# A change to a kernel

A Trainium2 kernel in raw Bass. Each change is traced through the code before it is run; then its result is given, and at the end why.

## The inputs

From the reference program:

~~~python
kernel_name = 'mk_conv_seq_d2_conv_nchw256_r4_c5ac1e'
~~~

The reference program's inputs, by name, type and shape:

~~~text
x: float32 [4, 64, 16, 16]
L0_conv_gamma: float32 [64]
L0_conv_beta: float32 [64]
L0_conv_w_qkv: float32 [192, 64]
L0_conv_w_proj: float32 [64, 64]
L0_conv_b_proj: float32 [64]
L1_conv_norm_g: float32 [64]
L1_conv_norm_b: float32 [64]
L1_conv_in_w: float32 [196, 64]
L1_conv_conv_w: float32 [128, 4]
L1_conv_conv_b: float32 [128]
L1_conv_dt_bias: float32 [4]
L1_conv_A_log: float32 [4]
L1_conv_Dp: float32 [4]
L1_conv_rms_w: float32 [64]
L1_conv_out_w: float32 [64, 64]
L1_conv_se1_w: float32 [16, 64]
L1_conv_se1_b: float32 [16]
L1_conv_se2_w: float32 [64, 16]
L1_conv_se2_b: float32 [64]
~~~

## The kernel

This version passes the check below. Parts that the changes do not touch are left out, as marked.

~~~python
import concourse.bass as bass
from concourse import mybir
from contextlib import ExitStack
import math
B, C, N = 4, 64, 256
BP = 2
PAIRS = B // BP
T = 128
NT = N // T
K = NT * BP
GROUP = C // 8
NH, HD, DS = 4, 16, 32
TAPS = 4
HID = C // 4
# ... lines 15 to 20 stand in the diff
L_CONVW, L_DTB, L_ALOG, L_INW, L_WZDT = 8, 12, 16, 20, 84
L_OUTW, L_OUTWT, L_SE1T, L_SE2T = 152, 280, 408, 424
L_COLS = 552
# ... lines 24 to 30 left out
def attention_mamba_kernel(nc: bass.Bass, x: bass.AP, early: bass.AP, late: bass.AP, out: bass.AP):
# ... lines 32 to 34 left out
    AX = mybir.AxisListType
    ART = artanh_coefficients(4)
    x_v = x.rearrange("(p b) c h w -> p (b c) (h w)", b=BP)
    out_v = out.rearrange("(p b) c h w -> p (b c) (h w)", b=BP)
    ctx = ExitStack()
# ... lines 40 to 45 stand in the diff
        pe_ = sb("params_early", [128, E_COLS])
        pl = sb("params_late", [128, L_COLS])
        ident = sb("ident", [128, 128])
        group_mean = sb("group_mean", [128, 128])
        after = sb("after", [128, 128])
        upto = sb("upto", [128, 128])
        minus_half = sb("minus_half", [128, 4])
        mix = sb("mix", [128, 2, 128])
        conv_in = sb("conv_in", [128, TAPS, C])
        conv_w = sb("conv_w", [128, 2, 128])
        diag_d = sb("diag_d", [C, C])
# ... lines 57 to 72 stand in the diff
        xT = sb("xT", [128, PAIRS, K, C])
        neg_max = sb("neg_max", [128, PAIRS, BP, NT])
        prob = sb("prob", [128, PAIRS, BP, NT, N])
        probT = sb("probT", [128, PAIRS, BP, NT, N])
# ... lines 77 to 79 left out
        hT = sb("hT", [128, PAIRS, N])
# ... lines 81 to 91 left out
        zg = sb("zg", [128, PAIRS, K, C])
# ... lines 93 to 102 left out
        am = sb("am", [128, PAIRS, K, NH, T])
        decay = sb("decay", [128, PAIRS, K, NH, T])
        gm = sb("gm", [128, PAIRS, K, T])
        att = sb("att", [128, PAIRS, K, NH, T])
# ... lines 107 to 111 left out
        yc = sb("yc", [128, PAIRS, BP, C])
        ys = sb("ys", [128, PAIRS, BP, C])
        y2 = sb("y2", [128, PAIRS, K, C])
        ysq = sb("ysq", [128, PAIRS, K, C])
        yss = sb("yss", [128, PAIRS, K])
        yve = sb("yve", [128, PAIRS, K])
# ... lines 118 to 130 stand in the diff
        ps_probT = [bank[3], bank[4]]
        ps_y = bank[5]
        ps_uT = bank[6]
        ps_conv = bank[7]
# ... lines 135 to 142 stand in the diff
        ps_se = bank[0]
        s_x = [sem(f"s_x{p}") for p in range(PAIRS)]
# ... lines 145 to 153 stand in the diff
        s_probT0, s_probT1 = sem("s_probT0"), sem("s_probT1")
        s_y, s_yread, s_h, s_hTp, s_hT = sem("s_y"), sem("s_yread"), sem("s_h"), sem("s_hTp"), sem("s_hT")
        s_lve, s_lrs, s_u, s_uTp = sem("s_lve"), sem("s_lrs"), sem("s_u"), sem("s_uTp")
        s_uclo, s_uchi = sem("s_uclo"), sem("s_uchi")
        s_convin, s_wconvp, s_wconv, s_se1p, s_se1 = (sem("s_convin"), sem("s_wconvp"), sem("s_wconv"),
                                                      sem("s_se1p"), sem("s_se1"))
        s_aexp, s_nega, s_diag, s_half = sem("s_aexp"), sem("s_nega"), sem("s_diag"), sem("s_half")
        s_conv, s_half_v, s_half_t, s_s, s_cs = (sem("s_conv"), sem("s_half_v"), sem("s_half_t"),
                                                 sem("s_s"), sem("s_cs"))
        s_zdt, s_zt, s_zg, s_dx = sem("s_zdt"), sem("s_zt"), sem("s_zg"), sem("s_dx")
        s_dn, s_de, s_dt, s_a = sem("s_dn"), sem("s_de"), sem("s_dt"), sem("s_a")
        s_am, s_S, s_decay = sem("s_am"), sem("s_S"), sem("s_decay")
        s_sT, s_dtx, s_bT, s_G, s_gm, s_att = (sem("s_sT"), sem("s_dtx"), sem("s_bT"), sem("s_G"),
                                               sem("s_gm"), sem("s_att"))
        s_wdtx, s_statep, s_state, s_carryp, s_carry = (sem("s_wdtx"), sem("s_statep"), sem("s_state"),
                                                        sem("s_carryp"), sem("s_carry"))
        s_inter, s_ys, s_yc, s_y2 = sem("s_inter"), sem("s_ys"), sem("s_yc"), sem("s_y2")
        s_yve, s_yrs, s_y3, s_y3Tp, s_y3T = sem("s_yve"), sem("s_yrs"), sem("s_y3"), sem("s_y3Tp"), sem("s_y3T")
        s_outp, s_hidp, s_hid, s_gatep, s_gatet = (sem("s_outp"), sem("s_hidp"), sem("s_hid"),
                                                   sem("s_gatep"), sem("s_gatet"))
        s_res = sem("s_res")
        s_vec, s_act = sem("s_vec"), sem("s_act")
        s_bn = sem("s_bn")
        block = ctx.enter_context(nc.Block())
        @block.sync
        def _(sync):
            sync.dma_start(xc[:, 0, :], x_v[0]).then_inc(s_x[0], 16)
            sync.dma_start(pe_[:, :], early).then_inc(s_early, 16)
            for p in range(PAIRS):
                sync.wait_ge(s_res, p + 1)
                sync.dma_start(out_v[p], res[:, p, :]).then_inc(s_out, 16)
            sync.wait_ge(s_out, 16 * PAIRS)
        @block.gpsimd
        def _(pool):
# ... lines 188 to 193 stand in the diff
            nc.gpsimd.memset(mix[:, :, :], 0.0).then_inc(s_zero, 1)
            pool.wait_ge(s_zero, 4)
            gv = group_mean[:, :].rearrange("c (g j) -> c g j", j=GROUP)
            gpat = [[-GROUP, 128 // GROUP], [0, GROUP]]
            mark(gv, 0.0, True, ALU.is_ge, 0, gpat, 1).then_inc(s_group, 1)
            pool.wait_ge(s_group, 1)
            nc.gpsimd.affine_select(out=gv, in_=gv, compare_op=ALU.is_ge, fill=0.0, base=GROUP - 1,
                                    pattern=[[GROUP, 128 // GROUP], [0, GROUP]],
# ... lines 202 to 209 stand in the diff
            nc.gpsimd.memset(uc[:, :, :, 0:TAPS - 1], 0.0).then_inc(s_zero, 1)
            nc.gpsimd.memset(vals[:, :, :, C:C + 1], 1.0).then_inc(s_zero, 1)
            pool.wait_ge(s_zero, 9)
            nc.gpsimd.affine_select(out=after[:, :], in_=after[:, :], compare_op=ALU.is_gt, fill=0.0, base=0,
# ... lines 214 to 219 stand in the diff
                    .then_inc(s_lrs, 1)
            def masked_decay(p):
                pool.wait_ge(s_a, p + 1)
                for k in range(K):
                    nc.gpsimd.affine_select(
# ... lines 225 to 240 stand in the diff
            def link(ins):
                done[0] += 1
                ins.then_inc(s_act, 1)
                act.wait_ge(s_act, done[0])
            act.dma_start(xc[:, 1, :], x_v[1]).then_inc(s_x[1], 16)
            act.dma_start(pl[:, :], late).then_inc(s_late, 16)
            act.wait_ge(s_mixp, 1)
            act.wait_ge(s_zero, 4)
            mp = ps_setup[:, 0:2 * C].rearrange("p (m c) -> p m c", m=2)
            for b in range(BP):
                nc.scalar.activation(mix[C * b:C * b + C, :, C * b:C * b + C], mp[C * b:C * b + C, :, :],
                                     ACT.Copy).then_inc(s_mix, 1)
            act.wait_ge(s_late, 16)
# ... lines 254 to 259 stand in the diff
                    .then_inc(s_keys, 1)
                act.wait_ge(s_valsp, p + 1)
                nc.scalar.activation(vals[:, p, :, 0:C],
                                     ps_proj[:, N:2 * N].rearrange("p (k c) -> p k c", k=K), ACT.Copy)\
                    .then_inc(s_vals, 1)
            def softmax(p, b):
                act.wait_ge(s_max, BP * p + b + 1)
                for i in range(NT):
                    nc.scalar.activation(prob[:, p, b, i, :], ps_score[b][:, N * i:N * i + N], ACT.Exp,
                                         bias=neg_max[:, p, b, i:i + 1]).then_inc(s_prob, 1)
            def probT_copy(p):
                act.wait_ge(s_probTp, BP * p + 2)
                nc.scalar.activation(probT[:, p, 1, :, :].rearrange("p i n -> p (i n)"), ps_probT[1][:, :],
                                     ACT.Copy).then_inc(s_probT1, 1)
            def h_copy(p):
                act.wait_ge(s_hTp, p + 1)
                nc.scalar.activation(hT[:, p, :], ps_y[:, 0:N], ACT.Copy).then_inc(s_hT, 1)
            def layer_affine(p):
                if p == 0:
                    act.wait_ge(s_zero, 8)
                act.wait_ge(s_uTp, p + 1)
                nc.scalar.activation(uc[0:C, p, :, TAPS - 1:TAPS - 1 + N],
                                     ps_uT[0:C, :].rearrange("p (b n) -> p b n", b=BP), ACT.Identity,
                                     scale=pl[0:C, L_NG:L_NG + 1], bias=pl[0:C, L_NB:L_NB + 1])\
                    .then_inc(s_uclo, 1)
            def gate_tanh(p):
                act.wait_ge(s_zdt, p + 1)
                act.wait_ge(s_dx, p + 1)
                nc.scalar.activation(zt[:, p, :, :],
                                     ps_zdt[:, 0:K * ZD].rearrange("p (k z) -> p k z", k=K)[:, :, 0:C],
# ... lines 290 to 296 stand in the diff
                                     scale=0.5, bias=half_bias[:, 0:1]).then_inc(s_half_t, 1)
                nc.scalar.activation(half_v[:, p, :, :].rearrange("p b n -> p (b n)"), cv, ACT.Identity,
                                     scale=0.5, bias=half_bias[:, 0:1]).then_inc(s_half_v, 1)
            def dt_exp(p):
                act.wait_ge(s_dn, p + 1)
# ... lines 302 to 308 stand in the diff
                nc.scalar.activation(state[C:C + DS, p, :, :].rearrange("p b c -> p (b c)"),
# ... lines 310 to 327 stand in the diff
            softmax(0, 1)
            probT_copy(0)
# ... lines 330 to 337 stand in the diff
            h_copy(1)
            layer_affine(1)
            for k in range(K):
                decays(0, k)
            dt_exp(1)
# ... lines 343 to 354 stand in the diff
            done = [0]
            def link(ins):
                done[0] += 1
                ins.then_inc(s_vec, 1)
                dve.wait_ge(s_vec, done[0])
            for p in range(PAIRS):
                dve.wait_ge(s_x[p], 16)
                nc.vector.bn_stats(gst[:, p, :], xc[:, p, :]).then_inc(s_vec, 1)
                done[0] += 1
            for p in range(PAIRS):
                dve.wait_ge(s_vec, p + 1)
                last = nc.vector.bn_aggr(gmv[:, p, :], gst[:, p, :])
# ... lines 367 to 392 stand in the diff
                    pe_[:, E_BPROJ:E_BPROJ + C].unsqueeze(1).to_broadcast([128, K, C]), ALU.add)\
                    .then_inc(s_xT, 1)
            def row_max(p, b):
                dve.wait_ge(s_score, NT * (BP * p + b) + NT)
                nc.vector.tensor_reduce(neg_max[:, p, b, :], ps_score[b][:, :].rearrange("p (i m) -> p i m", i=NT),
                                        AX.X, ALU.max, negate=True).then_inc(s_max, 1)
            def probT_copy(p):
                dve.wait_ge(s_probTp, BP * p + 1)
                nc.vector.tensor_copy(probT[:, p, 0, :, :].rearrange("p i n -> p (i n)"), ps_probT[0][:, :])\
                    .then_inc(s_probT0, 1)
            def residual(p):
                dve.wait_ge(s_y, p + 1)
                yv = ps_y[:, 0:K * (C + 1)].rearrange("p (k c) -> p k c", k=K)
                link(nc.vector.reciprocal(rden[:, p, :], yv[:, :, C]))
                nc.vector.tensor_tensor(ynorm[:, p, :, :], yv[:, :, 0:C],
                                        rden[:, p, :].unsqueeze(2).to_broadcast([128, K, C]), ALU.mult)\
                    .then_inc(s_yread, 1)
                dve.wait_ge(s_yread, p + 1)
                dve.wait_ge(s_xT, PAIRS)
                nc.vector.tensor_tensor(h[:, p, :, :], ynorm[:, p, :, :], xT[:, p, :, :], ALU.add)\
                    .then_inc(s_h, 1)
            def layer_norm(p):
                dve.wait_ge(s_h, p + 1)
                for k in range(K):
                    nc.vector.bn_stats(lst[:, p, k, :], h[:, p, k, :]).then_inc(s_bn, 1)
                for k in range(K):
                    dve.wait_ge(s_bn, 2 * K * p + k + 1)
                    nc.vector.bn_aggr(lmv[:, p, k, :], lst[:, p, k, :]).then_inc(s_bn, 1)
                dve.wait_ge(s_bn, 2 * K * (p + 1))
                nc.vector.tensor_scalar(lve[:, p, :], lmv[:, p, :, 1], EPS, None, ALU.add).then_inc(s_lve, 1)
            def layer_scale(p):
                dve.wait_ge(s_lrs, p + 1)
                for k in range(K):
                    nc.vector.tensor_scalar(u[:, p, k, :, :],
                                            h[:, p, k, :].unsqueeze(1).to_broadcast([128, 2, C]), lmv[:, p, k, 0:1],
                                            lrs[:, p, k:k + 1], ALU.subtract, ALU.mult).then_inc(s_u, 1)
            def layer_affine(p):
                if p == 0:
                    dve.wait_ge(s_zero, 8)
                dve.wait_ge(s_uTp, p + 1)
                nc.vector.tensor_scalar(uc[C:2 * C, p, :, TAPS - 2:TAPS - 2 + N],
# ... lines 434 to 440 stand in the diff
                    conv_in[:, :, :], pl[:, L_INW:L_INW + C].unsqueeze(1).to_broadcast([128, TAPS, C]),
                    pl[:, L_CONVW:L_CONVW + TAPS].unsqueeze(2).to_broadcast([128, TAPS, C]), ALU.mult)\
# ... lines 443 to 448 stand in the diff
                dve.wait_ge(s_zero, 9)
                for b in range(BP):
                    nc.vector.tensor_copy(se1[C * b:C * b + C, HID * b:HID * b + HID],
                                          ps_setup[C * b:C * b + C, 256:256 + HID]).then_inc(s_se1, 1)
            def dt_argument(p):
                dve.wait_ge(s_zdt, p + 1)
                zv = ps_zdt[:, 0:K * ZD].rearrange("p (k z) -> p k z", k=K)
                nc.vector.tensor_tensor(dx[:, p, :, :], zv[:, :, C:ZD],
                                        pl[:, L_DTB:L_DTB + NH].unsqueeze(1).to_broadcast([128, K, NH]),
                                        ALU.add).then_inc(s_dx, 1)
# ... lines 459 to 505 left out
            def mask_products(p):
# ... lines 507 to 509 left out
                nc.vector.tensor_tensor(gm[:, p, :, :], ps_G[:, :].rearrange("p (k t) -> p k t", k=K),
                                        upto[:, :].unsqueeze(1).to_broadcast([128, K, T]), ALU.mult)\
                    .then_inc(s_gm, 1)
                dve.wait_ge(s_gm, p + 1)
            def weigh(p, k):
                dve.wait_ge(s_decay, K * p + k + 1)
                nc.vector.tensor_tensor(att[:, p, k, :, :], decay[:, p, k, :, :],
                                        gm[:, p, k, :].unsqueeze(1).to_broadcast([128, NH, T]), ALU.mult)\
                    .then_inc(s_att, 1)
            def state_inputs(p):
                dve.wait_ge(s_decay, K * p + BP)
                dve.wait_ge(s_dtx, p + 1)
                nc.vector.tensor_tensor(
                    wdtx[:, p, :, :].rearrange("p b (h d) -> p b h d", h=NH),
# ... lines 524 to 609 stand in the diff
                for i in range(NT):
# ... lines 611 to 623 stand in the diff
                pe.wait_ge(s_keys, p + 1)
                for i in range(NT):
                    last = mm(ps_proj[:, N + T * i:N + T * i + T], xn[:, p, T * i:T * i + T], mix[:, 1, :],
                              start=True, stop=True)
                last.then_inc(s_valsp, 1)
            def scores(p, b):
                pe.wait_ge(s_keys, p + 1)
                if p > 0:
                    pe.wait_ge(s_prob, NT * (b + 1))
                for i in range(NT):
                    mm(ps_score[b][:, N * i:N * i + N], xn[C * b:C * b + C, p, T * i:T * i + T],
                       keys[C * b:C * b + C, p, :], start=True, stop=True).then_inc(s_score, 1)
            def transpose_prob(p, b):
                if p > 0:
                    pe.wait_ge([s_probT0, s_probT1][b], p)
                for i in range(NT):
                    pe.wait_ge(s_prob, NT * (BP * p + b) + i + 1)
                    for j in range(NT):
                        last = nc.tensor.transpose(ps_probT[b][:, N * j + T * i:N * j + T * i + T],
                                                   prob[:, p, b, i, T * j:T * j + T], ident[:, :])
                last.then_inc(s_probTp, 1)
            def attend(p, b):
                if b == 0:
# ... lines 647 to 652 stand in the diff
                for i in range(NT):
                    k = BP * i + b
                    for j in range(NT):
                        last = mm(ps_y[:, (C + 1) * k:(C + 1) * (k + 1)], probT[:, p, b, j, T * i:T * i + T],
                                  vals[:, p, BP * j + b, :], start=(j == 0), stop=(j == NT - 1))
                if b == BP - 1:
                    last.then_inc(s_y, 1)
            def transpose_h(p):
                pe.wait_ge(s_h, p + 1)
                for i in range(NT):
                    last = nc.tensor.transpose(ps_y[:, T * i:T * i + T],
                                               h[:, p, BP * i:BP * i + BP, :].rearrange("p b c -> p (b c)"),
                                               ident[:, :])
# ... lines 666 to 672 stand in the diff
                                        ident[:, :])
                mm(ps_setup[:, 256:256 + HID], pl[0:C, L_OUTW:L_OUTW + 2 * C], pl[0:C, L_SE1T:L_SE1T + HID],
                   start=True, stop=True).then_inc(s_wconvp, 1)
            def transpose_u(p):
                if p == 0:
                    pe.wait_ge(s_xT, PAIRS)
                else:
                    pe.wait_ge(s_bT, p)
                for k in range(K):
                    i, b = divmod(k, BP)
                    pe.wait_ge(s_u, K * p + k + 1)
                    last = nc.tensor.transpose(ps_uT[:, N * b + T * i:N * b + T * i + T],
                                               u[:, p, k, :, :].rearrange("p j c -> p (j c)"),
                                               ident[:, :])
                last.then_inc(s_uTp, 1)
            def gate_dt(p):
                pe.wait_ge(s_uclo, p + 1)
                if p == 0:
                    pe.wait_ge(s_vals, PAIRS)
                else:
                    pe.wait_ge(s_zg, p)
                for k in range(K):
                    i, b = divmod(k, BP)
                    at = TAPS - 1 + T * i
                    last = mm(ps_zdt[:, ZD * k:ZD * k + ZD], uc[0:C, p, b, at:at + T],
                              pl[0:C, L_WZDT:L_WZDT + ZD], start=True, stop=True)
                last.then_inc(s_zdt, 1)
# ... lines 700 to 711 left out
            def transpose_s(p):
# ... lines 713 to 721 left out
                last.then_inc(s_sT, 1)
            def products(p):
                pe.wait_ge(s_cs, p + 1)
                for k in range(K):
                    i, b = divmod(k, BP)
                    last = mm(ps_G[:, T * k:T * k + T], s[C:C + DS, p, b, T * i:T * i + T],
                              cs[C:C + DS, p, b, T * i:T * i + T], start=True, stop=True)
                last.then_inc(s_G, 1)
            def segment_sums(p, k):
                if p == 0 and k == 0:
                    pe.wait_ge(s_masks, 1)
# ... lines 733 to 742 stand in the diff
                pe.wait_ge(s_wdtx, p + 1)
                for b in range(BP):
                    mm(ps_mid[C:C + DS, C * b:C * b + C], bT[:, p, b, :], wdtx[:, p, b, :],
                       start=True, stop=True)
                if p == 0:
                    pe.wait_ge(s_masks, 2)
                mm(ps_mid[:, 256:256 + BP * NH], upto[:, :], a[:, p, BP:K, :].rearrange("p b h -> p (b h)"),
                   start=True, stop=True).then_inc(s_statep, 1)
            def carried(p):
                pe.wait_ge(s_state, p + 1)
                pe.wait_ge(s_carry, p + 1)
                for b in range(BP):
                    last = mm(ps_mid[:, 128 + C * b:128 + C * b + C], cs[C:C + DS, p, b, T:2 * T],
                              state[C:C + DS, p, b, :], start=True, stop=True)
                last.then_inc(s_inter, 1)
            def chunk_output(p, k):
                i, b = divmod(k, BP)
                if k == 0:
# ... lines 761 to 795 stand in the diff
                mm(ps_se[:, 1:2], pl[0:BP * HID, L_SE2T:L_SE2T + 128], hidden[:, p:p + 1],
                   start=True, stop=True).then_inc(s_gatep, 1)
            project(0)
            scores(0, 0)
# ... lines 800 to 807 stand in the diff
            attend(0, 1)
# ... lines 809 to 844 stand in the diff
    import concourse.bacc as bacc
# ... lines 846 to 888 left out
~~~

## The check

Each version is built for the chip and then run in the instruction-level simulator with its race detector on. The run must end, and the outputs must be finite and agree with the reference within bounds. A version can fail by a data race, a semaphore race, a deadlock, NaN or inf, wrong values, a read of memory that it has not written, or a refusal by the build. The simulator fills memory that was never written with NaN and refuses most reads of bytes that still belong to an earlier tile. The race detector takes semaphore waits and drains, with what follows from them, as order. Queue order serves between TensorE's matmuls and transposes, except in the row-tile case below; on another engine it does not order a compute instruction's write after an earlier compute instruction's read, whatever the distance. It also counts as data races, when nothing orders them, two engines on one PSUM bank and 32-partition quadrant, reads included; two matmuls from different row tiles of one tiling mode into one bank and quadrant; and two Pool instructions in which different Q7 cores both read or both write the same 16 partitions, the cores being counted from each operand's start partition. A wait on an engine's compute instruction covers its earlier compute instructions. Most reads of SBUF or PSUM bytes last written under another tensor's name are refused, padding included.

## Change 1, to the kernel above

~~~diff
--- before.py
+++ after.py
@@ -15,6 +15,7 @@
 ZD = C + NH
 UP = N + TAPS
 EPS = 1e-5
+WARM = {"start": 3584, "group": 1536}
 E_GAMMA, E_BETA, E_WQ, E_WK, E_WV, E_WPT, E_BPROJ = 0, 1, 2, 66, 194, 322, 386
 E_COLS = 450
 L_NG, L_NB, L_RMS, L_D, L_CONVB, L_SE2B, L_SE1B = 0, 1, 2, 3, 4, 5, 6
@@ -40,6 +41,7 @@
     with ctx:
         def sb(name, shape):
             return ctx.enter_context(nc.sbuf_tensor(name, shape, fp32))
+        busy = ctx.enter_context(nc.sbuf_tensor("busy", [128, 512], mybir.dt.bfloat16))
         def sem(name):
             return ctx.enter_context(nc.semaphore(name))
         xc = sb("xc", [128, PAIRS, N])
@@ -57,16 +59,16 @@
         se1 = sb("se1", [128, BP * HID])
         neg_a = sb("neg_a", [128, NH])
         half_bias = sb("half_bias", [128, 2])
+        half_rms = sb("half_rms", [128, 1])
         gst = sb("gst", [128, PAIRS, 6])
         gmv = sb("gmv", [128, PAIRS, 2])
-        gmq = sb("gmq", [128, 2, PAIRS])
         gsq = sb("gsq", [128, PAIRS])
-        gg = sb("gg", [128, 2, PAIRS])
+        gg = sb("gg", [128, PAIRS, 2])
+        ggsq = sb("ggsq", [128, PAIRS])
         gve = sb("gve", [128, PAIRS])
         grs = sb("grs", [128, PAIRS])
         gscale = sb("gscale", [128, PAIRS])
-        gms = sb("gms", [128, PAIRS])
-        gshift = sb("gshift", [128, PAIRS])
+        xm = sb("xm", [128, PAIRS, N])
         xn = sb("xn", [128, PAIRS, N])
         keys = sb("keys", [128, PAIRS, N])
         vals = sb("vals", [128, PAIRS, K, C + 1])
@@ -118,13 +120,14 @@
         yrs = sb("yrs", [128, PAIRS, K])
         y3 = sb("y3", [128, PAIRS, K, C])
         y3T = sb("y3T", [128, PAIRS, N])
-        ysum = sb("ysum", [128, PAIRS])
+        ysum = sb("ysum", [128, PAIRS, NT])
         hidden = sb("hidden", [BP * HID, PAIRS])
         gate_t = sb("gate_t", [128, PAIRS])
-        gate = sb("gate", [128, PAIRS])
+        base = sb("base", [128, PAIRS, N])
         res = sb("res", [128, PAIRS, N])
         bank = [ctx.enter_context(nc.psum_tensor(f"bank{i}", [128, 512], fp32)) for i in range(8)]
         ps_setup = bank[7]
+        ps_group = bank[5]
         ps_xT = bank[6]
         ps_proj = bank[0]
         ps_score = [bank[1], bank[2]]
@@ -135,8 +138,8 @@
         ps_zdt = bank[0]
         ps_sT = bank[6]
         ps_G = bank[7]
-        ps_S = [bank[1], bank[2], bank[3], bank[4]]
-        ps_ys = bank[5]
+        ps_S = [bank[1], bank[2], bank[3]]
+        ps_ys = [bank[5], bank[4]]
         ps_mid = bank[6]
         ps_y3T = bank[7]
         ps_out = bank[7]
@@ -145,9 +148,10 @@
         s_early, s_late, s_out = sem("s_early"), sem("s_late"), sem("s_out")
         s_zero, s_ident, s_group, s_masks = sem("s_zero"), sem("s_ident"), sem("s_group"), sem("s_masks")
         s_mixp, s_mix = sem("s_mixp"), sem("s_mix")
-        s_gmq, s_gg, s_gve, s_grs = sem("s_gmq"), sem("s_gg"), sem("s_gve"), sem("s_grs")
-        s_ggread = sem("s_ggread")
-        s_gshift, s_xn = sem("s_gshift"), sem("s_xn")
+        s_gsq, s_gg, s_gve, s_grs = sem("s_gsq"), sem("s_gg"), sem("s_gve"), sem("s_grs")
+        s_gread, s_gscale, s_xm, s_xn0, s_xn1 = (sem("s_gread"), sem("s_gscale"), sem("s_xm"), sem("s_xn0"),
+                                                 sem("s_xn1"))
+        s_busy = sem("s_busy")
         s_xTp, s_xT = sem("s_xTp"), sem("s_xT")
         s_keysp, s_valsp, s_keys, s_vals = sem("s_keysp"), sem("s_valsp"), sem("s_keys"), sem("s_vals")
         s_score, s_max, s_prob, s_probTp = sem("s_score"), sem("s_max"), sem("s_prob"), sem("s_probTp")
@@ -188,6 +192,7 @@
             def mark(ap, value, keep, compare, base, pattern, channel):
                 return nc.gpsimd.affine_select(out=ap, in_=ap, compare_op=compare, fill=value, base=base,
                                                pattern=pattern, channel_multiplier=channel)
+            nc.gpsimd.memset(busy[:, :], 0.0).then_inc(s_busy, 1)
             nc.gpsimd.memset(group_mean[:, :], 1.0 / GROUP).then_inc(s_zero, 1)
             nc.gpsimd.memset(ident[:, :], 0.0).then_inc(s_zero, 1)
             nc.gpsimd.memset(minus_half[:, :], -0.5).then_inc(s_zero, 1)
@@ -202,8 +207,6 @@
                                     channel_multiplier=-1).then_inc(s_group, 1)
             nc.gpsimd.affine_select(out=ident[:, :], in_=ident[:, :], compare_op=ALU.not_equal, fill=1.0,
                                     base=0, pattern=[[-1, 128]], channel_multiplier=1).then_inc(s_ident, 1)
-            pool.wait_ge(s_gve, 1)
-            nc.gpsimd.tensor_tensor(grs[:, :], gve[:, :], minus_half[:, 0:PAIRS], ALU.pow).then_inc(s_grs, 1)
             nc.gpsimd.memset(after[:, :], 1.0).then_inc(s_zero, 1)
             nc.gpsimd.memset(upto[:, :], 1.0).then_inc(s_zero, 1)
             nc.gpsimd.memset(se1[:, :], 0.0).then_inc(s_zero, 1)
@@ -214,6 +217,8 @@
                                     pattern=[[-1, 128]], channel_multiplier=1).then_inc(s_masks, 1)
             nc.gpsimd.affine_select(out=upto[:, :], in_=upto[:, :], compare_op=ALU.is_ge, fill=0.0, base=0,
                                     pattern=[[1, 128]], channel_multiplier=-1).then_inc(s_masks, 1)
+            pool.wait_ge(s_gve, 1)
+            nc.gpsimd.tensor_tensor(grs[:, :], gve[:, :], minus_half[:, 0:PAIRS], ALU.pow).then_inc(s_grs, 1)
             def layer_rstd(p):
                 pool.wait_ge(s_lve, p + 1)
                 nc.gpsimd.tensor_tensor(lrs[:, p, :], lve[:, p, :], minus_half[:, 0:K], ALU.pow)\
@@ -225,16 +230,18 @@
                         out=am[:, p, k, :, :], in_=a[:, p, k, :].unsqueeze(2).to_broadcast([128, NH, T]),
                         compare_op=ALU.is_ge, fill=0.0, base=0, pattern=[[0, NH], [1, T]],
                         channel_multiplier=-1).then_inc(s_am, 1)
-            def rms_rstd(p):
-                pool.wait_ge(s_yve, p + 1)
-                nc.gpsimd.tensor_tensor(yrs[:, p, :], yve[:, p, :], minus_half[:, 0:K], ALU.pow)\
-                    .then_inc(s_yrs, 1)
+            def rms_rstd(p, i):
+                pool.wait_ge(s_yve, NT * p + i + 1)
+                nc.gpsimd.tensor_tensor(yrs[:, p, BP * i:BP * i + BP], yve[:, p, BP * i:BP * i + BP],
+                                        minus_half[:, 0:BP], ALU.pow).then_inc(s_yrs, 1)
             layer_rstd(0)
             layer_rstd(1)
             masked_decay(0)
+            rms_rstd(0, 0)
+            rms_rstd(0, 1)
             masked_decay(1)
-            rms_rstd(0)
-            rms_rstd(1)
+            rms_rstd(1, 0)
+            rms_rstd(1, 1)
         @block.scalar
         def _(act):
             done = [0]
@@ -254,6 +261,12 @@
             link(nc.scalar.activation(neg_a[:, :], pl[:, L_ALOG:L_ALOG + NH], ACT.Exp))
             nc.scalar.mul(neg_a[:, :], neg_a[:, :], -1.0).then_inc(s_nega, 1)
             nc.scalar.mul(half_bias[:, :], pl[:, L_CONVB:L_CONVB + 2], 0.5).then_inc(s_half, 1)
+            nc.scalar.mul(half_rms[:, :], pl[:, L_RMS:L_RMS + 1], 0.5).then_inc(s_half, 1)
+            def group_norm(p):
+                act.wait_ge(s_gscale, 1)
+                act.wait_ge(s_xm, 1)
+                nc.scalar.activation(xn[:, p, :], xm[:, p, :], ACT.Identity, scale=gscale[:, p:p + 1],
+                                     bias=pe_[:, E_BETA:E_BETA + 1]).then_inc(s_xn1, 1)
             def keys_values(p):
                 act.wait_ge(s_keysp, p + 1)
                 nc.scalar.activation(keys[:, p, :], ps_proj[:, 0:N], ACT.Copy, scale=C ** -0.5)\
@@ -290,7 +303,7 @@
                                      ACT.Tanh, scale=0.5).then_inc(s_zt, 1)
             def conv_silu(p):
                 if p == 0:
-                    act.wait_ge(s_half, 1)
+                    act.wait_ge(s_half, 2)
                 act.wait_ge(s_conv, p + 1)
                 cv = ps_conv[:, :]
                 nc.scalar.activation(half_t[:, p, :, :].rearrange("p b n -> p (b n)"), cv, ACT.Tanh,
@@ -302,7 +315,8 @@
                 nc.scalar.activation(de[:, p, :], dn[:, p, :], ACT.Exp).then_inc(s_de, 1)
             def decays(p, k):
                 act.wait_ge(s_S, K * p + k + 1)
-                nc.scalar.activation(decay[:, p, k, :, :].rearrange("p h t -> p (h t)"), ps_S[k][:, :],
+                nc.scalar.activation(decay[:, p, k, :, :].rearrange("p h t -> p (h t)"),
+                                     ps_S[(K * p + k) % len(ps_S)][:, :],
                                      ACT.Exp).then_inc(s_decay, 1)
             def chunk_state(p):
                 act.wait_ge(s_statep, p + 1)
@@ -310,18 +324,18 @@
                                      ps_mid[C:C + DS, 0:BP * C], ACT.Copy).then_inc(s_state, 1)
                 nc.scalar.activation(carry[:, p, :, :].rearrange("p b h -> p (b h)"),
                                      ps_mid[:, 256:256 + BP * NH], ACT.Exp).then_inc(s_carry, 1)
-            def rms_weight(p):
-                act.wait_ge(s_y3Tp, p + 1)
-                nc.scalar.activation(y3T[:, p, :], ps_y3T[:, 0:N], ACT.Copy,
-                                     scale=pl[:, L_RMS:L_RMS + 1], accum_out=ysum[:, p:p + 1])\
-                    .then_inc(s_y3T, 1)
+            def rms_weight(p, i):
+                act.wait_ge(s_y3Tp, NT * p + i + 1)
+                nc.scalar.activation(y3T[:, p, T * i:T * i + T], ps_y3T[:, T * i:T * i + T], ACT.Copy,
+                                     scale=half_rms[:, :], accum_out=ysum[:, p, i:i + 1]).then_inc(s_y3T, 1)
             def squeeze(p):
                 act.wait_ge(s_hidp, p + 1)
-                nc.scalar.activation(hidden[:, p:p + 1], ps_se[0:BP * HID, 0:1], ACT.Relu, scale=1.0 / N,
+                nc.scalar.activation(hidden[:, p:p + 1], ps_se[0:BP * HID, 0:1], ACT.Relu, scale=2.0 / N,
                                      bias=pl[0:BP * HID, L_SE1B:L_SE1B + 1]).then_inc(s_hid, 1)
                 act.wait_ge(s_gatep, p + 1)
                 nc.scalar.activation(gate_t[:, p:p + 1], ps_se[:, 1:2], ACT.Tanh, scale=0.5,
                                      bias=half_bias[:, 1:2]).then_inc(s_gatet, 1)
+            group_norm(1)
             keys_values(0)
             keys_values(1)
             softmax(0, 0)
@@ -330,8 +344,8 @@
             softmax(1, 0)
             softmax(1, 1)
             h_copy(0)
+            probT_copy(1)
             layer_affine(0)
-            probT_copy(1)
             dt_exp(0)
             conv_silu(0)
             gate_tanh(0)
@@ -343,12 +357,16 @@
             conv_silu(1)
             gate_tanh(1)
             chunk_state(0)
-            for k in range(K):
+            rms_weight(0, 0)
+            for k in range(BP):
                 decays(1, k)
-            rms_weight(0)
+            rms_weight(0, 1)
+            for k in range(BP, K):
+                decays(1, k)
             squeeze(0)
             chunk_state(1)
-            rms_weight(1)
+            rms_weight(1, 0)
+            rms_weight(1, 1)
             squeeze(1)
         @block.vector
         def _(dve):
@@ -367,26 +385,26 @@
                 last.then_inc(s_vec, 1)
                 done[0] += 1
             dve.wait_ge(s_vec, done[0])
-            mean_c, var_c = gmv[:, :, 0], gmv[:, :, 1]
-            nc.vector.tensor_copy(gmq[:, 0, :], mean_c)
-            link(nc.vector.tensor_tensor(gsq[:, :], mean_c, mean_c, ALU.mult))
-            nc.vector.tensor_tensor(gmq[:, 1, :], gsq[:, :], var_c, ALU.add).then_inc(s_gmq, 1)
+            nc.vector.tensor_tensor(gsq[:, :], gmv[:, :, 0], gmv[:, :, 0], ALU.mult).then_inc(s_gsq, 1)
             dve.wait_ge(s_gg, 1)
-            link(nc.vector.tensor_copy(gg[:, :, :].rearrange("p m b -> p (m b)"),
-                                       ps_setup[:, 128:128 + 2 * PAIRS]))
-            link(nc.vector.tensor_tensor(gsq[:, :], gg[:, 0, :], gg[:, 0, :], ALU.mult))
-            nc.vector.scalar_tensor_tensor(gve[:, :], gg[:, 1, :], EPS, gsq[:, :], ALU.add, ALU.subtract)\
+            nc.vector.tensor_copy(gg[:, :, :].rearrange("p b m -> p (b m)"), ps_group[:, 0:2 * PAIRS])\
+                .then_inc(s_gread, 1)
+            dve.wait_ge(s_gread, 1)
+            link(nc.vector.tensor_tensor(ggsq[:, :], gg[:, :, 0], gg[:, :, 0], ALU.mult))
+            nc.vector.scalar_tensor_tensor(gve[:, :], gg[:, :, 1], EPS, ggsq[:, :], ALU.add, ALU.subtract)\
                 .then_inc(s_gve, 1)
+            for p in (1, 0):
+                nc.vector.tensor_scalar(xm[:, p, :], xc[:, p, :], gg[:, p, 0:1], None, ALU.subtract)\
+                    .then_inc(s_xm, 1)
             dve.wait_ge(s_early, 16)
             dve.wait_ge(s_grs, 1)
-            link(nc.vector.tensor_scalar(gscale[:, :], grs[:, :], pe_[:, E_GAMMA:E_GAMMA + 1], None, ALU.mult))
-            link(nc.vector.tensor_tensor(gms[:, :], gg[:, 0, :], gscale[:, :], ALU.mult))
-            link(nc.vector.tensor_scalar(gshift[:, :], gms[:, :], -1.0, pe_[:, E_BETA:E_BETA + 1],
-                                         ALU.mult, ALU.add))
-            for p in range(PAIRS):
-                nc.vector.tensor_scalar(xn[:, p, :], xc[:, p, :], gscale[:, p:p + 1], gshift[:, p:p + 1],
-                                        ALU.mult, ALU.add).then_inc(s_xn, 1)
-            for p in range(PAIRS):
+            nc.vector.tensor_scalar(gscale[:, :], grs[:, :], pe_[:, E_GAMMA:E_GAMMA + 1], None, ALU.mult)\
+                .then_inc(s_gscale, 1)
+            dve.wait_ge(s_gscale, 1)
+            dve.wait_ge(s_xm, 2)
+            nc.vector.tensor_scalar(xn[:, 0, :], xm[:, 0, :], gscale[:, 0:1], pe_[:, E_BETA:E_BETA + 1],
+                                    ALU.mult, ALU.add).then_inc(s_xn0, 1)
+            def tokens(p):
                 dve.wait_ge(s_xTp, PAIRS)
                 nc.vector.tensor_tensor(
                     xT[:, p, :, :], ps_xT[:, N * p:N * p + N].rearrange("p (k c) -> p k c", k=K),
@@ -434,7 +452,7 @@
                                         ps_uT[C:2 * C, :].rearrange("p (b n) -> p b n", b=BP),
                                         pl[C:2 * C, L_NG:L_NG + 1], pl[C:2 * C, L_NB:L_NB + 1],
                                         ALU.mult, ALU.add).then_inc(s_uchi, 1)
-            def weights():
+            def taps():
                 dve.wait_ge(s_late, 16)
                 dve.wait_ge(s_ident, 1)
                 nc.vector.tensor_tensor(
@@ -443,6 +461,7 @@
                     .then_inc(s_convin, 1)
                 nc.vector.tensor_scalar(diag_d[:, :], ident[0:C, 0:C], pl[0:C, L_D:L_D + 1], None, ALU.mult)\
                     .then_inc(s_diag, 1)
+            def weights():
                 dve.wait_ge(s_wconvp, 1)
                 nc.vector.tensor_copy(conv_w[:, :, :].rearrange("p k c -> p (k c)"), ps_setup[:, 0:256])\
                     .then_inc(s_wconv, 1)
@@ -524,86 +543,114 @@
                     dtx[:, p, 0:BP, :].rearrange("p b (h d) -> p b h d", h=NH),
                     decay[:, p, 0:BP, :, T - 1:T].to_broadcast([128, BP, NH, HD]), ALU.mult)\
                     .then_inc(s_wdtx, 1)
-            def gated(p):
+            def carried(p):
                 dve.wait_ge(s_inter, p + 1)
                 dve.wait_ge(s_carry, p + 1)
                 nc.vector.tensor_tensor(
                     yc[:, p, :, :].rearrange("p b (h d) -> p b h d", h=NH),
                     ps_mid[:, 128:256].rearrange("p (b h d) -> p b h d", b=BP, h=NH),
                     carry[:, p, :, :].unsqueeze(3).to_broadcast([128, BP, NH, HD]), ALU.mult).then_inc(s_yc, 1)
-                dve.wait_ge(s_yc, p + 1)
-                dve.wait_ge(s_ys, p + 1)
+            def gated(p, i):
+                dve.wait_ge(s_ys, NT * p + i + 1)
                 dve.wait_ge(s_zg, p + 1)
-                yv = ps_ys[:, 0:K * C].rearrange("p (k c) -> p k c", k=K)
-                nc.vector.tensor_tensor(y2[:, p, 0:BP, :], yv[:, 0:BP, :], zg[:, p, 0:BP, :], ALU.mult)
-                link(nc.vector.tensor_tensor(ys[:, p, :, :], yv[:, BP:K, :], yc[:, p, :, :], ALU.add))
-                nc.vector.tensor_tensor(y2[:, p, BP:K, :], ys[:, p, :, :], zg[:, p, BP:K, :], ALU.mult)\
-                    .then_inc(s_y2, 1)
-                dve.wait_ge(s_y2, p + 1)
-                link(nc.vector.tensor_tensor(ysq[:, p, :, :], y2[:, p, :, :], y2[:, p, :, :], ALU.mult))
-                link(nc.vector.tensor_reduce(yss[:, p, :], ysq[:, p, :, :], AX.X, ALU.add))
-                nc.vector.tensor_scalar(yve[:, p, :], yss[:, p, :], 1.0 / C, 4 * EPS, ALU.mult, ALU.add)\
-                    .then_inc(s_yve, 1)
-            def rms_scale(p):
-                dve.wait_ge(s_yrs, p + 1)
-                nc.vector.tensor_tensor(y3[:, p, :, :], y2[:, p, :, :],
-                                        yrs[:, p, :].unsqueeze(2).to_broadcast([128, K, C]), ALU.mult)\
+                yv = ps_ys[i][:, 0:BP * C].rearrange("p (b c) -> p b c", b=BP)
+                blocks = slice(BP * i, BP * i + BP)
+                if i > 0:
+                    dve.wait_ge(s_yc, p + 1)
+                    link(nc.vector.tensor_tensor(ys[:, p, :, :], yv, yc[:, p, :, :], ALU.add))
+                    yv = ys[:, p, :, :]
+                nc.vector.tensor_tensor(y2[:, p, blocks, :], yv, zg[:, p, blocks, :], ALU.mult).then_inc(s_y2, 1)
+                dve.wait_ge(s_y2, NT * p + i + 1)
+                link(nc.vector.tensor_tensor(ysq[:, p, blocks, :], y2[:, p, blocks, :], y2[:, p, blocks, :],
+                                             ALU.mult))
+                link(nc.vector.tensor_reduce(yss[:, p, blocks], ysq[:, p, blocks, :], AX.X, ALU.add))
+                nc.vector.tensor_scalar(yve[:, p, blocks], yss[:, p, blocks], 1.0 / C, 4 * EPS,
+                                        ALU.mult, ALU.add).then_inc(s_yve, 1)
+            def rms_scale(p, i):
+                dve.wait_ge(s_yrs, NT * p + i + 1)
+                blocks = slice(BP * i, BP * i + BP)
+                nc.vector.tensor_tensor(y3[:, p, blocks, :], y2[:, p, blocks, :],
+                                        yrs[:, p, blocks].unsqueeze(2).to_broadcast([128, BP, C]), ALU.mult)\
                     .then_inc(s_y3, 1)
             def finish(p):
-                dve.wait_ge(s_gatet, p + 1)
-                link(nc.vector.tensor_scalar(gate[:, p:p + 1], gate_t[:, p:p + 1], 0.5, 0.5, ALU.mult, ALU.add))
                 dve.wait_ge(s_outp, p + 1)
                 dve.wait_ge(s_hT, p + 1)
-                nc.vector.scalar_tensor_tensor(res[:, p, :], ps_out[:, 256:512], gate[:, p:p + 1], hT[:, p, :],
+                link(nc.vector.tensor_tensor(base[:, p, :], ps_out[:, 256:512], hT[:, p, :], ALU.add))
+                dve.wait_ge(s_gatet, p + 1)
+                nc.vector.scalar_tensor_tensor(res[:, p, :], ps_out[:, 256:512], gate_t[:, p:p + 1], base[:, p, :],
                                                ALU.mult, ALU.add).then_inc(s_res, 1)
-            weights()
+            taps()
+            tokens(0)
+            tokens(1)
             row_max(0, 0)
             row_max(0, 1)
             row_max(1, 0)
+            weights()
             probT_copy(0)
             row_max(1, 1)
             residual(0)
             layer_norm(0)
+            probT_copy(1)
             layer_scale(0)
-            probT_copy(1)
+            residual(1)
             layer_affine(0)
+            layer_norm(1)
             dt_argument(0)
-            residual(1)
+            layer_scale(1)
             softplus(0)
-            layer_norm(1)
             conv_silu(0)
-            layer_scale(1)
             gate_silu(0)
             token_inputs(0)
+            layer_affine(1)
             mask_products(0)
-            layer_affine(1)
             dt_argument(1)
-            for k in range(K):
-                weigh(0, k)
-                if k == BP - 1:
-                    state_inputs(0)
+            weigh(0, 0)
+            weigh(0, 1)
+            state_inputs(0)
+            weigh(0, 2)
+            weigh(0, 3)
+            gated(0, 0)
             softplus(1)
             conv_silu(1)
+            carried(0)
+            gated(0, 1)
             gate_silu(1)
-            gated(0)
+            rms_scale(0, 0)
             token_inputs(1)
             mask_products(1)
-            rms_scale(0)
-            for k in range(K):
-                weigh(1, k)
-                if k == BP - 1:
-                    state_inputs(1)
+            rms_scale(0, 1)
+            weigh(1, 0)
+            weigh(1, 1)
+            state_inputs(1)
+            weigh(1, 2)
+            weigh(1, 3)
+            gated(1, 0)
+            carried(1)
+            rms_scale(1, 0)
             finish(0)
-            gated(1)
-            rms_scale(1)
+            gated(1, 1)
+            rms_scale(1, 1)
             finish(1)
         @block.tensor
         def _(pe):
             mm = nc.tensor.matmul
+            def keep_busy(where, columns):
+                while columns > 0:
+                    mm(where[:, 0:min(columns, 512)], busy[:, 0:128], busy[:, 0:min(columns, 512)],
+                       start=True, stop=True)
+                    columns -= 512
+            pe.wait_ge(s_busy, 1)
+            keep_busy(ps_setup, WARM["start"])
             pe.wait_ge(s_early, 16)
             mm(ps_setup[:, 0:C], pe_[0:C, E_WK:E_WK + 2 * C], pe_[0:C, E_WQ:E_WQ + C], start=True, stop=True)
             mm(ps_setup[:, C:2 * C], pe_[0:C, E_WV:E_WV + 2 * C], pe_[0:C, E_WPT:E_WPT + C],
                start=True, stop=True).then_inc(s_mixp, 1)
+            pe.wait_ge(s_group, 2)
+            pe.wait_ge(s_gsq, 1)
+            gs = ps_group[:, 0:2 * PAIRS]
+            mm(gs, group_mean[:, :], gmv[:, :, :].rearrange("p b m -> p (b m)"), start=True, stop=False)
+            mm(gs.rearrange("p (b m) -> p b m", m=2)[:, :, 1], group_mean[:, :], gsq[:, :],
+               start=False, stop=True).then_inc(s_gg, 1)
             pe.wait_ge(s_ident, 1)
             for p in range(PAIRS):
                 pe.wait_ge(s_x[p], 16)
@@ -611,13 +658,11 @@
                     last = nc.tensor.transpose(ps_xT[:, (NT * p + i) * T:(NT * p + i + 1) * T],
                                                xc[:, p, T * i:T * i + T], ident[:, :])
                 last.then_inc(s_xTp, 1)
-            pe.wait_ge(s_group, 2)
-            pe.wait_ge(s_gmq, 1)
-            pe.wait_ge(s_mix, BP)
-            mm(ps_setup[:, 128:128 + 2 * PAIRS], group_mean[:, :], gmq[:, :, :].rearrange("p m b -> p (m b)"),
-               start=True, stop=True).then_inc(s_gg, 1)
+            keep_busy(ps_proj, WARM["group"])
             def project(p):
-                pe.wait_ge(s_xn, p + 1)
+                pe.wait_ge([s_xn0, s_xn1][p], 1)
+                if p == 0:
+                    pe.wait_ge(s_mix, BP)
                 if p > 0:
                     pe.wait_ge(s_vals, p)
                 mm(ps_proj[:, 0:N], mix[:, 0, :], xn[:, p, :], start=True, stop=True).then_inc(s_keysp, 1)
@@ -647,6 +692,7 @@
                     pe.wait_ge(s_vals, p + 1)
                     if p == 0:
                         pe.wait_ge(s_zero, 9)
+                        pe.wait_ge(s_gread, 1)
                     else:
                         pe.wait_ge(s_hT, p)
                 pe.wait_ge([s_probT0, s_probT1][b], p + 1)
@@ -666,7 +712,7 @@
                 last.then_inc(s_hTp, 1)
             def weights():
                 pe.wait_ge(s_convin, 1)
-                pe.wait_ge(s_gve, 1)
+                pe.wait_ge(s_mix, BP)
                 for j in range(2):
                     nc.tensor.transpose(ps_setup[:, T * j:T * j + T],
                                         conv_in[:, 2 * j:2 * j + 2, :].rearrange("p k c -> p (k c)"),
@@ -733,10 +779,11 @@
                     pe.wait_ge(s_prob, NT * B)
                     pe.wait_ge(s_probT0, PAIRS)
                     pe.wait_ge(s_probT1, PAIRS)
-                if p > 0:
-                    pe.wait_ge(s_decay, K * (p - 1) + k + 1)
+                before = K * p + k - len(ps_S)
+                if before >= 0:
+                    pe.wait_ge(s_decay, before + 1)
                 pe.wait_ge(s_am, K * p + k + 1)
-                mm(ps_S[k][:, :], after[:, :], am[:, p, k, :, :].rearrange("p h t -> p (h t)"),
+                mm(ps_S[(K * p + k) % len(ps_S)][:, :], after[:, :], am[:, p, k, :, :].rearrange("p h t -> p (h t)"),
                    start=True, stop=True).then_inc(s_S, 1)
             def chunk_state(p):
                 pe.wait_ge(s_bT, p + 1)
@@ -761,35 +808,39 @@
                     if p == 0:
                         pe.wait_ge(s_diag, 1)
                         pe.wait_ge(s_hT, PAIRS)
-                    else:
-                        pe.wait_ge(s_y2, p)
                     pe.wait_ge(s_dtx, p + 1)
-                mm(ps_ys[:, C * k:C * k + C], s[0:C, p, b, T * i:T * i + T], diag_d[:, :],
+                if p > 0 and b == 0:
+                    pe.wait_ge(s_y2, NT * (p - 1) + i + 1)
+                mm(ps_ys[i][:, C * b:C * b + C], s[0:C, p, b, T * i:T * i + T], diag_d[:, :],
                    start=True, stop=False)
                 pe.wait_ge(s_att, K * p + k + 1)
                 for hd in range(NH):
-                    last = mm(ps_ys[:, C * k + HD * hd:C * k + HD * hd + HD], att[:, p, k, hd, :],
+                    at = C * b + HD * hd
+                    last = mm(ps_ys[i][:, at:at + HD], att[:, p, k, hd, :],
                               dtx[:, p, k, HD * hd:HD * hd + HD], start=False, stop=(hd == NH - 1))
-                if k == K - 1:
+                if b == BP - 1:
                     last.then_inc(s_ys, 1)
-            def transpose_y3(p):
-                pe.wait_ge(s_y3, p + 1)
-                pe.wait_ge(s_gm, min(p + 2, PAIRS))
-                if p > 0:
-                    pe.wait_ge(s_res, p)
-                for i in range(NT):
-                    last = nc.tensor.transpose(ps_y3T[:, T * i:T * i + T],
-                                               y3[:, p, BP * i:BP * i + BP, :].rearrange("p b c -> p (b c)"),
-                                               ident[:, :])
-                last.then_inc(s_y3Tp, 1)
+            def transpose_y3(p, i):
+                pe.wait_ge(s_y3, NT * p + i + 1)
+                if i == 0:
+                    pe.wait_ge(s_gm, min(p + 2, PAIRS))
+                    if p > 0:
+                        pe.wait_ge(s_res, p)
+                else:
+                    pe.wait_ge(s_y3T, NT * p + i)
+                nc.tensor.transpose(ps_y3T[:, T * i:T * i + T],
+                                    y3[:, p, BP * i:BP * i + BP, :].rearrange("p b c -> p (b c)"),
+                                    ident[:, :]).then_inc(s_y3Tp, 1)
             def out_project(p):
-                pe.wait_ge(s_y3T, p + 1)
+                pe.wait_ge(s_y3T, NT * (p + 1))
                 if p == 0:
                     pe.wait_ge(s_zg, PAIRS)
                 else:
                     pe.wait_ge(s_gatet, p)
-                mm(ps_se[0:BP * HID, 0:1], se1[:, :], ysum[:, p:p + 1], start=True, stop=True)\
-                    .then_inc(s_hidp, 1)
+                for i in range(NT):
+                    last = mm(ps_se[0:BP * HID, 0:1], se1[:, :], ysum[:, p, i:i + 1],
+                              start=(i == 0), stop=(i == NT - 1))
+                last.then_inc(s_hidp, 1)
                 mm(ps_out[:, 256:512], pl[:, L_OUTWT:L_OUTWT + 128], y3T[:, p, :], start=True, stop=True)\
                     .then_inc(s_outp, 1)
                 pe.wait_ge(s_hid, p + 1)
@@ -800,8 +851,8 @@
             scores(0, 1)
             project(1)
             weights()
+            scores(1, 0)
             transpose_prob(0, 0)
-            scores(1, 0)
             transpose_prob(0, 1)
             scores(1, 1)
             attend(0, 0)
@@ -809,36 +860,40 @@
             transpose_prob(1, 0)
             transpose_prob(1, 1)
             transpose_h(0)
-            transpose_u(0)
             attend(1, 0)
             attend(1, 1)
+            transpose_u(0)
             gate_dt(0)
             convolve(0)
             transpose_h(1)
             transpose_s(0)
             products(0)
             transpose_u(1)
+            gate_dt(1)
             for k in range(K):
                 segment_sums(0, k)
-            gate_dt(1)
+            for k in range(BP):
+                chunk_output(0, k)
             convolve(1)
-            for k in range(K):
-                chunk_output(0, k)
             chunk_state(0)
             carried(0)
+            for k in range(BP, K):
+                chunk_output(0, k)
             transpose_s(1)
             products(1)
+            transpose_y3(0, 0)
+            transpose_y3(0, 1)
             for k in range(K):
                 segment_sums(1, k)
-            transpose_y3(0)
             for k in range(BP):
                 chunk_output(1, k)
             out_project(0)
+            chunk_state(1)
+            carried(1)
             for k in range(BP, K):
                 chunk_output(1, k)
-            chunk_state(1)
-            carried(1)
-            transpose_y3(1)
+            transpose_y3(1, 0)
+            transpose_y3(1, 1)
             out_project(1)
 def kernel(**inputs):
     import numpy as np
~~~

### Trace

1. Hunks in order.
- Constants: `WARM`, 3584 and 1536 columns.
- Buffers: adds `busy` (bf16, [128, 512]), `half_rms`, `ggsq`, `xm`, `base`; `gg` becomes [128, PAIRS, 2]; `ysum` gains an NT axis; `gmq`, `gms`, `gshift`, `gate` go.
- Banks: `ps_group` = 5; `ps_S` shrinks to banks 1, 2, 3; `ps_ys` becomes banks 5 and 4.
- Semaphores: `s_gsq`, `s_gread`, `s_gscale`, `s_xm`, `s_xn0`, `s_xn1`, `s_busy` replace `s_gmq`, `s_ggread`, `s_gshift`, `s_xn`.
- Pool: memset of `busy`; `grs` power after the masks; `rms_rstd` split by i.
- Scalar: `half_rms`, `group_norm(1)`, `rms_weight` split, squeeze scale 2/N, new order.
- Vector: group statistics, `xm`, `tokens`, `taps`, `carried`, split `gated` and `rms_scale`, `finish` through `base`, new order.
- Tensor: dummy matmuls, statistics in two matmuls, split chunk and y3 work, new order.

2. Dummy matmuls. `pe.wait_ge(s_busy, 1)` follows the memset of all of `busy`, so no NaN bytes are read. 3584 gives seven trips of 512 columns into bank 7, and 1536 gives three into bank 0. Operands are bf16, K=128, and 512 fp32 columns fill exactly one bank. No other engine touches either bank that early: the first reader of bank 7 waits `s_mixp`, and the first of bank 0 waits `s_keysp`. Later writes there are TensorE's own, in queue order, with `start=True`.

3. Group statistics. The first matmul reads `gmv` and `group_mean`. `s_gsq` is raised by a Vector instruction issued after a wait for every `bn_aggr`, and `s_group` 2 covers the mask. It writes columns mean0, var0, mean1, var1 with the start flag. The second adds the group mean of `gsq` on columns 1 and 3, where the bits are now set; the Trainium skill's PSUM page says that a matmul without first_mm adds there. The result is mean and E[x²], and `gve` = E[x²] + EPS − mean². Correct. The matmul with the stop flag does not write the even columns; that page calls the flag without effect on hardware.

4. Does bank 5 get overwritten before the copy of `gg`? `attend(0,0)` now waits `s_gread`, and it is the next writer of bank 5. Closed there.

5. Normalisation. `xm` is issued for p=1 and then p=0; `group_norm(1)` needs the first and waits `s_xm` ≥ 1. It also reads `pe_[:, E_BETA...]` with no `s_early` wait. `act.wait_ge(s_gscale, 1)` comes from a Vector instruction placed after `dve.wait_ge(s_early, 16)`, so the DMA is ordered through it. `xn[:,0]` waits `s_gscale` 1 and `s_xm` 2. `project(p)` selects `s_xn0` or `s_xn1`. (x−mean)·scale+beta equals the old form.

6. `mix` and bank 7. `project(0)` waits `s_mix` 2, and `weights()` on TensorE waits it too before overwriting the columns Scalar read. `grs` no longer stands before the masks, but Pool's chain needs nothing from them; `minus_half` is covered by the wait for `s_zero` 4. `taps()` still raises `s_convin` before any PSUM-dependent work.

7. Rotation of `ps_S`. Index n = 4p+k uses `ps_S[n%3]`. n=3 reuses bank 1 and waits `s_decay` ≥ 1; n=4 waits 2; n=7 waits 5, the read of n=4. Each wait names the previous user. Banks 1 to 3 are freed of scores and probabilities by the k=0 waits on `s_prob` 8, `s_probT0` 2 and `s_probT1` 2.

8. `ps_ys`. Bank 4's last reader is Scalar's `probT_copy(1)`, covered by `s_probT1` 2 in the earlier `segment_sums(0,0)`. Bank 5 waits `s_hT` 2. For p=1, i=0 waits `s_y2` ≥ 1 and i=1 waits 2. `gated(0,1)` reads bank 4 into `ys`, linked before the second `s_y2`. While Vector reads bank 5 for i=0, the next chunk goes to bank 4, so there is no collision. Within a bank, block b=0 is finished before b=1's start flag clears bits.

9. Bank 7 at the tail. `transpose_y3(0,0)` waits `s_y3` 1 and `s_gm` 2. `transpose_y3(0,1)` waits `s_y3T` 1, so Scalar's read of the first half is over. `out_project(0)` waits `s_y3T` 2. `transpose_y3(1,0)` waits `s_res` 1, after both reads in `finish(0)`. For p=1 the second half waits `s_y3T` 3. No pair of engines meets there.

10. Bank 6. `chunk_state(0)` overwrites `ps_uT` of p=1. `gate_dt(1)` waited `s_uclo` 2, and `s_wdtx` 1 comes from Vector after `layer_affine(1)`. The deciding waits of `transpose_s` are in left-out lines, as are those of `convolve`; nothing is concluded from them. In printed order, `carried(0)` writes before `transpose_s(1)` as in the old version.

11. Tail arithmetic. `half_rms` gives y/2, so `ysum` is halved and 2/N restores the mean. `res` = (o/2)·tanh + (o/2 + h) = o·sigmoid + h. The gate agrees. `half_rms` is ordered by `s_half` 2 in `conv_silu(0)` on the same engine. The two `ysum` matmuls accumulate in ps_se column 0, first with start.

12. Deadlock, front half. Scores(1,0) waits `s_prob` 2, which needs `row_max(0,0)` only. Vector's `weights()` waits `s_wconvp`, issued before scores(1,0). `row_max(1,1)` follows `probT_copy(0)`, fed by transpose_prob(0,0), which TensorE issues before scores(1,1). `attend(1,1)` needs Scalar's `probT_copy(1)`, now before `layer_affine(0)`, whose `transpose_u(0)` now comes after attend. Consistent.

13. Deadlock, back half. `gate_dt(1)` waits `s_zg` 1 and `s_uclo` 2; neither depends on `segment_sums`. `gated(0,0)` needs chunk outputs 0 and 1, issued before `convolve(1)`. Vector `carried(0)` needs Scalar `chunk_state(0)`, after `gate_tanh(1)`, after `dt_argument(1)`: all earlier. `rms_weight(0,1)` stands between decays(1,1) and decays(1,2); `transpose_y3(0,1)` needs `rms_scale(0,1)`, before `weigh(1,0)`. `segment_sums(1,3)` needs decay 5, which is ahead of that. `squeeze(0)` follows decays(1,3); Vector `carried(1)` waits TensorE after `out_project(0)`, which needs only att 6. `finish(0)` precedes `gated(1,1)`, with no back edge. Pool's `rms_rstd(0,1)` before `masked_decay(1)` needs no p=1 mask.

14. Weighing. No fault is found in printed lines. The riskiest new access is the write of `ps_ys[1]` into bank 4 beside Vector reads, closed by `pe.wait_ge(s_y2, NT * (p - 1) + i + 1)` and `s_probT1`. The remaining risk lies in the left-out waits of `transpose_s` against the changed meaning of `s_y2`. A pass is forecast.

Verdict before the run: it passes the check (chance of passing: 87 in 100).

### Result

The version passed the check.

## Why change 1 passed

A near version deadlocked:

~~~text
DeadlockException: Deadlock detected!
simulate(): machine quiescent with 38 timeline(s) still parked — deadlock:
  core 0 I-148: parked on SemWait { wait: SyncWait { sync_type: semaphore, id: 141, ant_name: Some("s_uTp"), wait_mode: sem_ge_imm, wait_value: Some(1), wait_reg: None }, receive_overhead_ns: 8 }
  core 0 I-289: parked on SemWait { wait: SyncWait { sync_type: semaphore, id: 133, ant_name: Some("s_y"), wait_mode: sem_ge_imm, wait_value: Some(2), wait_reg: None }, receive_overhead_ns: 7 }
  core 0 I-55: parked on SemWait { wait: SyncWait { sync_type: semaphore, id: 194, ant_name: Some("s_res"), wait_mode: sem_ge_imm, wait_value: Some(1), wait_reg: None }, receive_overhead_ns: 0 }
[cut]
~~~

From that version to this one:

~~~diff
--- before.py
+++ after.py
@@ -345,6 +345,6 @@
             softmax(1, 1)
             h_copy(0)
+            probT_copy(1)
             layer_affine(0)
-            probT_copy(1)
             dt_exp(0)
             conv_silu(0)
@@ -600,7 +600,7 @@
             softplus(0)
             conv_silu(0)
-            layer_affine(1)
             gate_silu(0)
             token_inputs(0)
+            layer_affine(1)
             mask_products(0)
             dt_argument(1)
~~~

The near version broke on the order of `probT_copy(1)` and `layer_affine(0)` on Scalar. The change moves `transpose_u(0)` behind `attend(1, 1)` on TensorE.

`attend(1, 1)` runs `pe.wait_ge([s_probT0, s_probT1][b], p + 1)`, so it needs `s_probT1` at 2. Only Scalar's `probT_copy(1)` supplies the second increment. `layer_affine(0)` waits for `s_uTp` 1, which `transpose_u(0)` raises.

With `layer_affine(0)` first, Scalar waits for `transpose_u(0)`, TensorE stands before it in `attend(1, 1)`, and that wait needs the copy queued behind Scalar's wait. This is a cycle.

The near version had that order. Its message fits: I-148 is parked on `s_uTp` ≥ 1, and I-289 on `s_y` ≥ 2, the wait of Vector's `residual(1)`. Vector reaches its own `layer_affine(0)` only after `residual(1)`, so I-148 is Scalar's. The TensorE wait is not in the printed part. The repair also moves Vector's `layer_affine(1)`; Vector, parked in `residual(1)`, had not reached it, so the message says nothing about that move.

Here `probT_copy(1)` stands before `layer_affine(0)`. `attend(1, 1)` can finish and `transpose_u(0)` follows. The rule comes from the code: a wait must not stand ahead, on its own queue, of the increment its signaller needs.

In the kernel before the change, `transpose_u(0)` preceded `attend(1, 0)`, so the old Scalar order was safe.

On a chip. No chip run of this version is shown, and a pass in the simulator leaves that open.

The trace in hindsight. The forecast was right, and step 12 decided it: "now before `layer_affine(0)`, whose `transpose_u(0)` now comes after attend".

- Step 2, "with `start=True`", is too wide: the second `ysum` matmul in `out_project` writes bank 0 with `start=(i == 0)` false, as step 11 implies.
- Step 6, "before any PSUM-dependent work", is false: Vector copies `ps_group` into `gg` before `taps()`.
- Step 12, "needs `row_max(0,0)` only", is false: scores(1,0) also waits for `s_keys` 2, and `softmax(0, 0)` follows `keys_values(1)` on Scalar, so `project(1)` is needed too.
- Step 13, "needs only att 6", is false: `out_project(0)` also waits for `s_y3T` 2, `s_zg` 2 and `s_hid` 1, though att 6 is right for `chunk_output(1, 1)`.

Step 10 left the waits of `transpose_s` open, since they are left out; the pass settles that doubt for the simulator only.

To carry over. When a TensorE step is moved behind another, list what the overtaken step waits for, and check that each other engine issues that increment before its own wait on the moved step.
